# A change to a kernel

A Trainium2 kernel in raw Bass. Each change is traced through the code before it is run; then its result is given, and at the end why.

## The inputs

From the reference program:

~~~python
kernel_name = 'mk_adj_resnorm_d4_adj_r2_17e9ee'
~~~

The reference program's inputs, by name, type and shape:

~~~text
x: float32 [16, 512, 256]
adj: float32 [16, 512, 512]
L0_gnn_W1: float32 [256, 256]
L0_gnn_b1: float32 [256]
L0_gnn_W2: float32 [256, 256]
L0_gnn_b2: float32 [256]
L0_gnn_W3: float32 [256, 256]
L0_gnn_b3: float32 [256]
L1_gnn_W: float32 [256, 256]
L1_gnn_a: float32 [512, 1]
L2_gnn_W: float32 [256, 512]
L3_gnn_Wp: float32 [8, 256, 32]
L3_gnn_bp: float32 [8, 32]
L3_gnn_C: float32 [8, 32, 32]
~~~

## The kernel

This version passes the check below. Parts that the changes do not touch are left out, as marked.

~~~python
from contextlib import ExitStack
import concourse.bass as bass
from concourse import mybir
fp32 = mybir.dt.float32
f32r = mybir.dt.float32r
ALU = mybir.AluOpType
ACT = mybir.ActivationFunctionType
P = 128
NEG_INF = -9.0e15
ALPHA = 0.2
# ... lines 11 to 21 stand in the diff
        self.sem, self.names = sem, names
        self.place = {n: i + 1 for i, n in enumerate(names)}
        self.given = 0
    def at(self, name, graph):
        return graph * len(self.names) + self.place[name]
    def one(self, name):
        assert self.names[self.given % len(self.names)] == name, (name, self.names[self.given % len(self.names)])
        self.given += 1
        return 1
def build(nc, x, adj, W1, b1, W2, b2, W3, b3, gatW, gata, sageW, Wp, bp, C, out):
    B, N, F = x.shape
    T = N // P
    K = F // P
    H, _, DH = Wp.shape
    HT = P // DH
    with ExitStack() as ctx:
        def sb(name, shape, dt=fp32):
            return ctx.enter_context(nc.sbuf_tensor(name, shape, dt))
        def sem(name):
            return ctx.enter_context(nc.semaphore(name))
        adjN = sb("adjN", [P, T, N])
        adjF = [sb(f"adjF{i}", [P, T, N]) for i in range(2)]
        adjH = [sb(f"adjH{i}", [P, T, N], f32r) for i in range(2)]
        adjL = sb("adjL", [P, T, N], f32r)
        x0, x1, x2, x3 = (sb(f"x{i}", [P, T, F]) for i in range(4))
        xTH, xTL = sb("xTH", [P, K, N], f32r), sb("xTL", [P, K, N], f32r)
        sH, sL = sb("sH", [P, T, F], f32r), sb("sL", [P, T, F], f32r)
        E = sb("E", [P, T, N])
        pH, pL = sb("pH", [P, T, N], f32r), sb("pL", [P, T, N], f32r)
        zt_at = nc.sbuf_base
        zTH, zTL = sb("zTH", [P, K, N], f32r), sb("zTL", [P, K, N], f32r)
        A = sb("A", [P, T, F])
# ... lines 54 to 75 left out
        stage1 = adjF[1][:].rearrange("p t n -> p (t n)")
# ... lines 77 to 82 left out
        deg = [sb(f"deg{i}", [P, T]) for i in range(2)]
        rdeg = sb("rdeg", [P, T])
        wcol = sb("wcol", [P, T, 2])
        smax, nmax, ssum, rsum = (sb(n, [P, T]) for n in ("smax", "nmax", "ssum", "rsum"))
        stats = {s: sb(f"stats{s}", [P, T, 6]) for s in "FB"}
        mv = {s: sb(f"mv{s}", [P, T, 2]) for s in "FB"}
# ... lines 89 to 119 stand in the diff
        pool_turn, dve_turn = sem("pool_turn"), sem("dve_turn")
        raw_loaded, zeroed, w_split, w_moved, w_copied = (
            sem(n) for n in ("raw_loaded", "zeroed", "w_split", "w_moved", "w_copied"))
        RAW_LOADS = 4 + 1 + 1 + K + 3 + 1 + H
        SPREADS = 6 * 2
        SETUP_SPLITS = 15
        f_units = F_pe.names
        f_bank = {u: i % 3 for i, u in enumerate(f_units)}
        f_reader = {}
# ... lines 129 to 141 stand in the diff
            b_reader[u] = (B_act, u)
        b_reader["ag0"], b_reader["ag1"] = (B_dve, "u0"), (B_dve, "u1")
        def hold(eng, turn, events, name, graph):
            eng.wait_ge(events.sem, events.at(name, graph))
            eng.sem_inc(turn, 1)
        def f32(ap):
            return ap.bitcast(fp32)
        def walk(front, back, graph_f, graph_b):
            for step in ORDER:
                half, name = step.split(".", 1)
                if half == "F" and graph_f is not None:
                    front(name, graph_f[0], graph_f[1])
                if half == "B" and graph_b is not None:
# ... lines 155 to 164 left out
        def _(sp):
            def load_adj(b):
                sp.dma_start(adjN[:], adj[b].rearrange("(t p) m -> p t m", p=P)).then_inc(adj_loaded, 16)
            def load_x(b):
                sp.dma_start(x0[:], x[b].rearrange("(t p) f -> p t f", p=P)).then_inc(x_loaded, 16)
            for i, w in enumerate((W1, W2, W3, gatW)):
                sp.dma_start(rawW[:, i], w.rearrange("(k p) f -> p k f", p=P)).then_inc(raw_loaded, 16)
            sp.dma_start(rawSage, sageW.rearrange("(o p) f -> p o f", p=P)).then_inc(raw_loaded, 16)
            with nc.allow_non_contiguous_dma(reason="512 numbers, once"):
                sp.dma_start(rawaSK, gata.rearrange("(s p) o -> p (s o)", p=P)).then_inc(raw_loaded, 16)
            load_adj(0)
            load_x(0)
            for k in range(K):
                sp.dma_start(rawWp[:, k, :].rearrange("p (h j) -> p h j", j=DH),
                             Wp[:, k * P:(k + 1) * P, :].rearrange("h p j -> p h j")).then_inc(raw_loaded, 16)
            with nc.allow_non_contiguous_dma(reason="256 numbers each, once"):
                sp.dma_start(bias1[:], b1.rearrange("(k p) -> p k", p=P)).then_inc(raw_loaded, 16)
                sp.dma_start(bias2[:], b2.rearrange("(k p) -> p k", p=P)).then_inc(raw_loaded, 16)
                sp.dma_start(biasp[:], bp.rearrange("(k h) j -> (h j) k", k=K)).then_inc(raw_loaded, 16)
            sp.dma_start(bias3[:, 0, :], b3.rearrange("(o f) -> o f", o=1).broadcast_to([P, F])).then_inc(raw_loaded, 16)
            sp.wait_ge(zeroed, 1)
            for h in range(H):
                r = h % HT * DH
                sp.dma_start(rawC[r:r + DH, h // HT, r:r + DH], C[h]).then_inc(raw_loaded, 16)
            def front(name, b, p):
                if name == "s0.1":
# ... lines 191 to 198 stand in the diff
                    dst = rep[:].rearrange("p (k h) n -> p k h n", k=K)[s * DH:(s + 1) * DH, :, h, :]
                    sp.dma_start(f32(dst), f32(part[h * DH:(h + 1) * DH])).then_inc(heads_spread[h // 2], 16)
            def back(name, b, p):
                if name == "Xp1":
                    sp.wait_ge(B_dve.sem, B_dve.at("Xp1", b))
                    for h in (0, 1):
                        spread(repP, (XpH, XpL, XpH), h)
                if name == "Xc1":
                    sp.wait_ge(B_dve.sem, B_dve.at("Xc1", b))
                    for h in (0, 1):
                        spread(repC, (XcH, XcH, XcL), h)
# ... lines 210 to 217 stand in the diff
            with sp.Fori(1, B - 3, 2) as g:
                walk(front, back, (g + 1, 0), (g, 1))
                walk(front, back, (g + 2, 1), (g + 1, 0))
            last = B - 1
            def front_last(name, b, p):
                if b < last:
                    front(name, b, p)
            walk(front_last, back, (B - 2, 0), (B - 3, 1))
            walk(front_last, back, (B - 1, 1), (B - 2, 0))
            walk(front, back, None, (B - 1, 1))
            sp.wait_ge(out_stored, 16 * B)
            sp.sem_inc(pool_turn, 1)
        @block.gpsimd
        def _(pool):
            pool.memset(rawC, 0.0).then_inc(zeroed, 1)
            pool.memset(ident[:], 0.0).then_inc(zeroed, 1)
            pool.memset(mhalf[:], -0.5).then_inc(zeroed, 1)
            pool.wait_ge(zeroed, 3)
# ... lines 236 to 251 stand in the diff
                if name == "xT1":
                    pool.wait_ge(F_pe.sem, F_pe.at("xT1", b))
                    pool.tensor_tensor(x0[:], x0[:], bias3[:].broadcast_to([P, T, F]), ALU.add).then_inc(ev.sem, ev.one("xb"))
                if name == "aL":
# ... lines 256 to 282 stand in the diff
            def front(name, b, p):
                ev = F_act
                def psum(unit):
                    act.wait_ge(F_pe.sem, F_pe.at(unit, b))
# ... lines 287 to 293 stand in the diff
                        last.then_inc(ev.sem, ev.one("deg"))
                elif name[:2] in ("xT", "yT"):
                    k = int(name[2])
                    act.activation(xTH[:, k, :], psum(name)[:], ACT.Copy).then_inc(ev.sem, ev.one(name))
                elif name[0] == "s":
                    q = int(name[3])
                    act.activation(sH[:, 2 * q:2 * q + 2, :], psum(name)[:].rearrange("p (t f) -> p t f", t=2),
                                   ACT.Copy).then_inc(ev.sem, ev.one(name))
                elif name[:2] in ("a0", "a1"):
                    h = int(name[3])
                    if name == "a0.0":
                        act.wait_ge(ev.sem, ev.at("deg", b))
                    bank = psum(name)
                    if name[:2] == "a1":
# ... lines 308 to 313 stand in the diff
                elif name[0] == "z":
                    t = int(name[1])
                    bank = psum("bc")
                    if t == 0:
                        act.wait_ge(ev.sem, ev.at("wc", b))
                    act.activation(E[:, t, :], bank[:], ACT.Identity, bias=wcol[:, t, 1:2]).then_inc(ev.sem, ev.one(name))
                elif name[0] == "e":
                    t = int(name[1])
# ... lines 322 to 327 stand in the diff
                    act.wait_ge(F_dve.sem, F_dve.at("rs", b))
                    for j in range(2):
                        t = 2 * q + j
                        last = act.activation(sH[:, t, :], bank[:, j * F:(j + 1) * F], ACT.Copy, scale=rsum[:, t:t + 1])
                    last.then_inc(ev.sem, ev.one(name))
                elif name[:2] == "at":
                    q = int(name[2])
                    act.activation(E[:, q, :], psum(name)[:], ACT.Relu, scale=-1.0).then_inc(ev.sem, ev.one(f"r{q}"))
                    act.wait_ge(ev.sem, ev.at(f"r{q}", b))
                    act.activation(E[:, q, :], E[:, q, :], ACT.Exp, scale=-1.0).then_inc(ev.sem, ev.one(name))
            def back(name, b, p):
                ev = B_act
                def psum(unit):
                    act.wait_ge(B_pe.sem, B_pe.at(unit, b))
                    return BB[:, b_bank[unit], :]
                if name[:2] in ("zT", "vT"):
                    k = int(name[2])
                    act.activation(zTH[:, k, :], psum(name), ACT.Copy).then_inc(ev.sem, ev.one(name))
                elif name[0] in "GA" or name[:2] == "Xn":
                    q = int(name[-1])
                    dst = {"G": gH, "A": A, "X": XpN}[name[0]]
                    act.activation(dst[:, 2 * q:2 * q + 2, :], psum(name).rearrange("p (t f) -> p t f", t=2),
                                   ACT.Copy).then_inc(ev.sem, ev.one(name))
                elif name[:2] == "Xp":
                    g = int(name[2])
                    act.activation(XpH[:, g, :], psum(name), ACT.Identity, bias=biasp[:, g:g + 1]).then_inc(ev.sem, ev.one(name))
                elif name[:2] == "Xc":
                    g = int(name[2])
                    act.activation(XcH[:, g, :], psum(name), ACT.Copy).then_inc(ev.sem, ev.one(name))
                elif name[0] == "S":
                    i = int(name[1])
                    for j in range(2):
# ... lines 360 to 369 stand in the diff
            act.wait_ge(w_split, SETUP_SPLITS)
            graphs(act, front, back)
        @block.vector
        def _(dve):
            done = [0]
            def split(hi, lo, whole):
                dve.tensor_copy(hi, whole).then_inc(w_split, 1)
                done[0] += 1
                dve.wait_ge(w_split, done[0])
                dve.tensor_tensor(lo, whole, f32(hi), ALU.subtract).then_inc(w_split, 1)
                done[0] += 1
# ... lines 381 to 386 left out
            for part in range(2):
                for k in range(K):
                    if k == 0:
                        dve.wait_ge(w_moved, part + 1)
                    bank = FB[part][:, k * F:(k + 1) * F]
                    dve.tensor_copy(sgH[:, k, part * F:(part + 1) * F], bank).then_inc(w_copied, 1)
                dve.wait_ge(w_copied, 2 * part + 2)
                for k in range(K):
                    last = dve.tensor_tensor(sgL[:, k, part * F:(part + 1) * F], FB[part][:, k * F:(k + 1) * F],
# ... lines 396 to 399 left out
            split(cH[:], cL[:], FB[2][:, 0:K * P].rearrange("p (k f) -> p k f", k=K))
# ... lines 401 to 404 left out
            dve.tensor_copy(wa[:], BB[:, 1, 0:2 * K].rearrange("p (k s) -> p k s", k=K)).then_inc(w_split, 1)
            done[0] += 1
            dve.wait_ge(w_split, done[0])
# ... lines 408 to 427 stand in the diff
                    dve.wait_ge(F_act.sem, F_act.at(unit, b))
# ... lines 429 to 439 stand in the diff
                    q = int(name[3])
# ... lines 441 to 449 stand in the diff
                    rows = x0[:, 2 * q:2 * q + 2, :]
                    dve.wait_ge(F_pe.sem, F_pe.at(name, b))
                    if q == 0:
# ... lines 453 to 462 stand in the diff
                    dve.wait_ge(F_act.sem, F_act.at(name, b))
                    if t == 0:
                        dve.wait_ge(F_pool.sem, F_pool.at("mask", b))
                    dve.scalar_tensor_tensor(out=e, in0=e, scalar=ALPHA, in1=e, op0=ALU.mult, op1=ALU.max)\
                        .then_inc(ev.sem, ev.one(f"l{t}"))
                    hold(dve, dve_turn, ev, f"l{t}", b)
                    dve.tensor_tensor_reduce(out=e, in0=e, in1=f32(pH[:, t, :]), scale=1.0, scalar=-3.0e38, op0=ALU.add,
                                             op1=ALU.max, accum_out=smax[:, t:t + 1]).then_inc(ev.sem, ev.one(f"m{t}"))
                    dve.wait_ge(ev.sem, ev.at(f"m{t}", b))
# ... lines 472 to 483 stand in the diff
                    dve.wait_ge(F_act.sem, F_act.at(name, b))
                    for j in range(2):
                        t = 2 * q + j
                        last = dve.scalar_tensor_tensor(out=sL[:, t, :], in0=FB[f_bank[name]][:, j * F:(j + 1) * F],
                                                        scalar=rsum[:, t:t + 1], in1=f32(sH[:, t, :]),
                                                        op0=ALU.mult, op1=ALU.subtract)
                    last.then_inc(ev.sem, ev.one(name))
                elif name[:2] == "at":
                    q = int(name[2])
                    rows = x1[:, 2 * q:2 * q + 2, :]
                    dve.wait_ge(F_act.sem, F_act.at(name, b))
                    dve.scalar_tensor_tensor(out=E[:, q, :], in0=FB[f_bank[name]][:], scalar=0.0, in1=E[:, q, :],
                                             op0=ALU.max, op1=ALU.add).then_inc(ev.sem, ev.one(f"r{q}"))
# ... lines 497 to 512 stand in the diff
                ev = B_dve
                def low(dst, unit, hi):
                    dve.wait_ge(B_act.sem, B_act.at(unit, b))
                    bank = BB[:, b_bank[unit], :]
                    if len(dst.shape) == 3:
                        bank = bank.rearrange("p (t f) -> p t f", t=dst.shape[1])
                    dve.tensor_tensor(dst, bank, f32(hi), ALU.subtract).then_inc(ev.sem, ev.one(unit))
                if name == "zT0":
                    dve.wait_ge(F_act.sem, F_act.at("deg", b))
                    dve.tensor_scalar(rdeg[:], deg[p][:], DEG_EPS, None, ALU.max).then_inc(ev.sem, ev.one("rd0"))
                    dve.wait_ge(ev.sem, ev.at("rd0", b))
                    dve.reciprocal(rdeg[:], rdeg[:]).then_inc(ev.sem, ev.one("rdeg"))
                if name[:2] in ("zT", "vT"):
                    k = int(name[2])
                    low(zTL[:, k, :], name, zTH[:, k, :])
# ... lines 528 to 535 stand in the diff
                    for j in range(2):
                        t = 2 * q + j
                        last = dve.scalar_tensor_tensor(out=A[:, t, :], in0=bank[:, j * F:(j + 1) * F],
                                                        scalar=rdeg[:, t:t + 1], in1=A[:, t, :], op0=ALU.mult, op1=ALU.add)
                    last.then_inc(ev.sem, ev.one(f"u{q}"))
                    rows = x2[:, 2 * q:2 * q + 2, :]
# ... lines 542 to 551 stand in the diff
                    dve.scalar_tensor_tensor(out=XpL[:, g, :], in0=BB[:, b_bank[name], :], scalar=biasp[:, g:g + 1],
                                             in1=f32(XpH[:, g, :]), op0=ALU.add, op1=ALU.subtract)\
                        .then_inc(ev.sem, ev.one(name))
                elif name[:2] == "Xc":
                    g = int(name[2])
                    low(XcL[:, g, :], name, XcH[:, g, :])
                elif name[0] == "S":
                    i = int(name[1])
                    m = i % T
                    for j in range(2):
                        dve.wait_ge(B_pe.sem, B_pe.at(f"S{i}.{j}", b))
                        if i >= 2:
                            dve.wait_ge(B_pe.sem, B_pe.at(f"PV{i - 2}", b))
                        dve.tensor_tensor(attn[(2 * i + j) % 4][:], BB[:, 2 * j:2 * j + 2, :],
                                          adjF[p][:, m:m + 1, :].broadcast_to([P, 2, N]), ALU.mult)\
                            .then_inc(ev.sem, ev.one(f"S{i}.{j}"))
                elif name[0] == "T":
                    G = int(name[1])
                    dve.wait_ge(B_pe.sem, B_pe.at(name, b))
                    bank = BB[:, G, :].rearrange("p (t j k) -> p t j k", t=T, j=2)
                    for g in range(K):
                        f0 = g * P + G * 2 * DH
# ... lines 574 to 583 stand in the diff
            pe.wait_ge(zeroed, 4)
            pe.wait_ge(raw_loaded, 16 * RAW_LOADS)
            for part in range(2):
                for k in range(K):
                    for o in range(K):
                        last = pe.transpose(FB[part][:, k * F + o * P:k * F + (o + 1) * P],
                                            rawSage[:, o, part * F + k * P:part * F + (k + 1) * P], ident[:])
                last.then_inc(w_moved, 1)
            for g in range(K):
                last = pe.transpose(FB[2][:, g * P:(g + 1) * P], rawC[:, g, :], ident[:])
# ... lines 594 to 613 left out
            def front(name, b, p):
# ... lines 615 to 618 left out
                bank = FB[f_bank[name]]
# ... lines 620 to 622 left out
                elif not (isinstance(b, int) and b == 0):
                    before = [v for v in f_units if f_bank[v] == f_bank[name]][-1]
                    who, what = f_reader[before]
# ... lines 626 to 628 left out
                if name[:2] == "aT":
# ... lines 630 to 632 left out
                    for n in tt:
                        last = pe.transpose(bank[:, n * P:(n + 1) * P], tile(adjN, n, m), ident[:])
                elif name[:2] in ("xT", "yT"):
                    k = int(name[2])
# ... lines 637 to 643 stand in the diff
                elif name[0] == "s" or name[:2] == "wh":
                    q = int(name[-1])
                    l = 3 if name[0] == "w" else int(name[1])
                    if q == 0 and l < 3:
                        pe.wait_ge(F_dve.sem, F_dve.at(("xT1", "a0.1", "a1.1")[l], b))
                    for j in range(2):
                        t = 2 * q + j
                        last = product(bank[:, j * F:(j + 1) * F],
                                       [((tile(xTH, k, t), tile(xTL, k, t)), (wH[:, l, k, :], wL[:, l, k, :])) for k in range(K)])
                elif name[:2] in ("a0", "a1"):
                    h = int(name[3])
                    if h == 0:
                        pe.wait_ge(F_dve.sem, F_dve.at(f"s{name[1]}.1", b))
                        if name[1] == "0":
                            pe.wait_ge(F_dve.sem, F_dve.at("aL2", b))
                            pe.wait_ge(F_pool.sem, F_pool.at("aL3", b))
                    last = product(bank[:], [((tile(sH, m, h), tile(sL, m, h)), (adjH[p][:, m, :], adjL[:, m, :])) for m in tt])
                elif name[:2] == "a2":
                    q = int(name[3])
                    if q == 0:
                        pe.wait_ge(F_dve.sem, F_dve.at("s2.1", b))
                    for j in range(2):
                        n = 2 * q + j
                        last = product(bank[:, j * F:(j + 1) * F],
                                       [((tile(adjH[p], m, n), tile(adjL, m, n)), (sH[:, m, :], sL[:, m, :])) for m in tt])
                elif name == "wc":
                    pe.wait_ge(F_dve.sem, F_dve.at("yT1", b))
                    for t in tt:
                        last = product(bank[:, 2 * t:2 * t + 2],
                                       [((tile(xTH, k, t), tile(xTL, k, t)), (waH[:, k, :], waL[:, k, :])) for k in range(K)])
                elif name == "bc":
                    last = product(bank[:], [((wbH[:, k, :], wbL[:, k, :]), (xTH[:, k, :], xTL[:, k, :])) for k in range(K)])
                elif name[:2] == "at":
                    q = int(name[2])
                    if q == 0:
                        pe.wait_ge(F_dve.sem, F_dve.at("wh1", b))
                        pe.wait_ge(F_pool.sem, F_pool.at("pL3", b))
                    for j in range(2):
                        s = 2 * q + j
                        last = product(bank[:, j * F:(j + 1) * F],
                                       [((tile(pH, t, s), tile(pL, t, s)), (sH[:, t, :], sL[:, t, :])) for t in tt])
                last.then_inc(ev.sem, ev.one(name))
            def back(name, b, p):
                ev = B_pe
                def tile(a, k, t):
                    return a[:, k, t * P:(t + 1) * P]
                if name in b_units:
                    u = b_units.index(name)
                    bank = BB[:, b_bank[name], :]
                    if u >= 4:
                        who, what = b_reader[b_units[u - 4]]
                        pe.wait_ge(who.sem, who.at(what, b))
                    elif not (isinstance(b, int) and b == 0):
                        what = ("T0", "T1", "S7.1", "S7.1")[u]
                        pe.wait_ge(B_dve.sem, B_dve.at(what, b - 1))
                if name[:2] in ("zT", "vT"):
# ... lines 700 to 708 stand in the diff
                elif name[0] in "GA":
                    q = int(name[1])
                    if name == "G0":
                        pe.wait_ge(B_dve.sem, B_dve.at("zT1", b))
                    c0 = F if name[0] == "G" else 0
                    for j in range(2):
                        t = 2 * q + j
                        last = product(bank[:, j * F:(j + 1) * F],
                                       [((tile(zTH, k, t), tile(zTL, k, t)), (sgH[:, k, c0:c0 + F], sgL[:, k, c0:c0 + F]))
                                        for k in range(K)])
                elif name[:2] == "ag":
                    q = int(name[2])
                    if q == 0:
                        pe.wait_ge(B_dve.sem, B_dve.at("G1", b))
# ... lines 723 to 726 left out
                elif name[:2] == "Xp":
                    g = int(name[2])
                    if g == 0:
                        pe.wait_ge(B_dve.sem, B_dve.at("vT1", b))
                    last = product(bank, [((wpH[:, k, g * P:(g + 1) * P], wpL[:, k, g * P:(g + 1) * P]),
                                           (zTH[:, k, :], zTL[:, k, :])) for k in range(K)])
                elif name[:2] == "Xc":
                    g = int(name[2])
                    if g == 0:
                        pe.wait_ge(B_dve.sem, B_dve.at("Xp1", b))
# ... lines 737 to 744 left out
                elif name[0] == "S":
                    i = int(name[1])
                    G, m = divmod(i, T)
                    for j in range(2):
# ... lines 749 to 751 left out
                        else:
                            pe.wait_ge(B_dve.sem, B_dve.at(f"S{i - 1}.{j}", b))
# ... lines 754 to 759 left out
                        last.then_inc(ev.sem, ev.one(f"S{i}.{j}"))
                elif name[:2] == "PV":
                    i = int(name[2])
                    G, m = divmod(i, T)
                    if i == 0:
                        pe.wait_ge(B_act.sem, B_act.at("Xn1", b))
                    if i == T:
                        pe.wait_ge(B_act.sem, B_act.at("PV0", b))
                    pe.wait_ge(B_act.sem, B_act.at(f"S{i}.1", b))
# ... lines 769 to 775 left out
                elif name[0] == "T":
                    G = int(name[1])
                    if G == 0:
                        pe.wait_ge(B_dve.sem, B_dve.at("S7.1", b))
                    pe.wait_ge(B_act.sem, B_act.at(f"PV{G}", b))
# ... lines 781 to 802 left out
~~~

## The check

Each version is built for the chip and then run in the instruction-level simulator with its race detector on. The run must end, and the outputs must be finite and agree with the reference within bounds. A version can fail by a data race, a semaphore race, a deadlock, NaN or inf, wrong values, a read of memory that it has not written, or a refusal by the build. The simulator fills memory that was never written with NaN and refuses most reads of bytes that still belong to an earlier tile. The race detector takes semaphore waits and drains, with what follows from them, as order. Queue order serves between TensorE's matmuls and transposes, except in the row-tile case below; on another engine it does not order a compute instruction's write after an earlier compute instruction's read, whatever the distance. It also counts as data races, when nothing orders them, two engines on one PSUM bank and 32-partition quadrant, reads included; two matmuls from different row tiles of one tiling mode into one bank and quadrant; and two Pool instructions in which different Q7 cores both read or both write the same 16 partitions, the cores being counted from each operand's start partition. A wait on an engine's compute instruction covers its earlier compute instructions. Most reads of SBUF or PSUM bytes last written under another tensor's name are refused, padding included.

## Change 1, to the kernel above

~~~diff
--- before.py
+++ after.py
@@ -11,11 +11,11 @@
 LN_EPS = 1e-5
 DEG_EPS = 1e-6
 ORDER = """
-F.aT0 F.aT1 B.zT0 B.zT1 F.aT2 F.aT3 F.xT0 F.xT1 B.G0 B.G1 F.s0.0 F.s0.1 B.A0 B.A1 B.ag0 B.ag1 F.aL B.ln3
-F.a0.0 F.a0.1 B.vT0 B.vT1 F.s1.0 F.s1.1 B.Xp0 B.Xp1 F.a1.0 B.Xc0 B.Xc1 F.a1.1 B.Xn0 B.Xn1
-F.s2.0 F.s2.1 B.S0 F.a2.0 B.S1 F.a2.1 B.PV0 F.ln1 B.S2 B.PV1 F.yT0 F.yT1 B.S3 B.PV2 F.wc F.bc
-F.z0 F.z1 B.S4 B.PV3 F.z2 F.z3 F.e0 F.e1 B.S5 B.PV4 F.e2 F.e3 F.wh0 F.wh1 B.S6 B.PV5 F.at0 B.S7 B.PV6 F.at1
-F.ln2 B.PV7 B.T0 B.T1 B.ln4
+F.aT0 F.aT1 F.aT2 F.aT3 F.xT0 F.xT1 F.s0.0 B.zT0 B.zT1 F.s0.1 B.G0 B.G1 B.ag0 B.ag1 F.aL B.A0 B.n3.0 B.A1 B.n3.1
+F.a0.0 F.a0.1 B.vT0 B.vT1 F.s1.0 B.Xp0 F.s1.1 B.Xp1 F.a1.0 B.Xc0 B.Xc1 F.a1.1 B.Xn0 B.Xn1
+F.s2.0 B.S0 F.s2.1 B.S1 F.a2.0 B.PV0 F.n1.0 B.S2 F.a2.1 B.PV1 F.n1.1 B.S3 B.PV2 F.yT0 F.yT1 B.S4 B.PV3 F.wc F.bc
+F.z0 F.z1 B.S5 B.PV4 F.z2 F.z3 F.e0 F.e1 F.wh0 F.wh1 F.e2 F.e3 B.S6 B.PV5 F.rs F.at0 F.n2.0 B.S7 B.PV6 F.at1 F.n2.1
+B.PV7 B.T0 B.T1 B.n4.0 B.n4.1
 """.split()
 class Events:
     def __init__(self, sem, names):
@@ -89,31 +89,75 @@
         veps = {s: sb(f"veps{s}", [P, T]) for s in "FB"}
         nmean = {s: sb(f"nmean{s}", [P, T]) for s in "FB"}
         rstd = {s: sb(f"rstd{s}", [P, T]) for s in "FB"}
-        shift = {s: sb(f"shift{s}", [P, T]) for s in "FB"}
         mhalf = sb("mhalf", [P, T])
         FB = [ctx.enter_context(nc.psum_tensor(f"FB{i}", [P, 512], fp32)) for i in range(3)]
         BB = ctx.enter_context(nc.psum_tensor("BB", [P, 4, 512], fp32))
         PV = ctx.enter_context(nc.psum_tensor("PVb", [P, 512], fp32))
         tt = range(T)
-        F_pe = Events(sem("front_pe"), "aT0 aT1 aT2 aT3 xT0 xT1 s0.0 s0.1 a0.0 a0.1 s1.0 s1.1 a1.0 a1.1 s2.0 s2.1 "
-                      "a2.0 a2.1 yT0 yT1 wc bc wh0 wh1 at0 at1".split())
-        F_act = Events(sem("front_act"), "aT0 aT1 aT2 aT3 deg xT0 xT1 s0.0 s0.1 a0.0 a0.1 s1.0 s1.1 a1.0 a1.1 "
-                       "s2.0 s2.1 yT0 yT1 wc z0 z1 z2 z3 e0 e1 e2 e3 wh0 wh1 r0 at0 r1 at1".split())
-        F_dve = Events(sem("front_dve"),
-                       "aH0 aH1 aH2 aH3 xT0 xT1 s0.0 s0.1 aL0 aL2 h0.0 a0.0 h0.1 a0.1 s1.0 s1.1 h1.0 a1.0 h1.1 a1.1 "
-                       "s2.0 s2.1 a2.0 a2.1 bn1 mv1 ve1 yT0 yT1 "
-                       "l0 m0 n0 l1 m1 n1 l2 m2 n2 l3 m3 n3 pH0 pL0 pH1 pH2 pL2 pH3 "
-                       "rs wh0 wh1 r0 at0 r1 at1 bn2 mv2 ve2".split())
-        F_pool = Events(sem("front_pool"), "xb aL1 aL3 mask rstd1 shift1 ln1 pL1 pL3 rstd2 shift2 ln2".split())
-        B_pe = Events(sem("back_pe"), "zT0 zT1 G0 G1 A0 A1 ag0 ag1 vT0 vT1 Xp0 Xp1 Xc0 Xc1 Xn0 Xn1 "
-                      "S0.0 S0.1 S1.0 S1.1 PV0 S2.0 S2.1 PV1 S3.0 S3.1 PV2 S4.0 S4.1 PV3 S5.0 S5.1 PV4 "
-                      "S6.0 S6.1 PV5 S7.0 S7.1 PV6 PV7 T0 T1".split())
-        B_act = Events(sem("back_act"), ("zT0 zT1 G0 G1 A0 A1 vT0 vT1 Xp0 Xp1 Xc0 Xc1 Xn0 Xn1 "
-                       "S0.0 S0.1 S1.0 S1.1 S2.0 S2.1 S3.0 S3.1 S4.0 S4.1 PV0 S5.0 S5.1 S6.0 S6.1 S7.0 S7.1 "
-                       "PV1").split())
-        B_dve = Events(sem("back_dve"), ("rd0 rdeg zT0 zT1 G0 G1 u0 ag0 u1 ag1 bn3 mv3 ve3 vT0 vT1 Xp0 Xp1 Xc0 Xc1 "
-                       + " ".join(f"S{i}.{j}" for i in range(8) for j in range(2)) + " T0 T1 bn4 mv4 ve4").split())
-        B_pool = Events(sem("back_pool"), "rstd3 shift3 ln3 rstd4 shift4 ln4".split())
+        def signals(half, engine, table):
+            steps = [s_[2:] for s_ in ORDER if s_[0] == half]
+            return Events(sem(f"{'front' if half == 'F' else 'back'}_{engine}"),
+                          [e for s_ in steps for e in table(s_)])
+        def kind(step):
+            return step.rstrip("0123456789").rstrip(".") if "." in step else step.rstrip("0123456789")
+        def f_pe_signals(s_):
+            return [s_] if kind(s_) in ("aT", "xT", "s0", "s1", "s2", "a0", "a1", "a2", "yT", "wc", "bc", "wh", "at") else []
+        def f_act_signals(s_):
+            k = kind(s_)
+            if k == "aT":
+                return [s_, "h" + s_] + (["deg"] if s_ == "aT3" else [])
+            if k in ("xT", "s0", "s1", "s2", "yT", "wc", "z", "wh"):
+                return [s_]
+            if k in ("a0", "a1"):
+                return [s_, "h" + s_]
+            if k == "e":
+                return [s_, "h" + s_]
+            return [f"r{s_[-1]}", s_] if k == "at" else []
+        def f_dve_signals(s_):
+            k = kind(s_)
+            if k in ("xT", "s0", "s1", "s2", "a0", "a1", "a2", "yT", "wh", "rs"):
+                return [s_]
+            if k == "aL":
+                return ["aL0", "aL2"]
+            if k in ("n1", "n2"):
+                return [x_ + s_[1:] for x_ in ("bn", "mv", "ve")]
+            if k == "z":
+                return [x_ + s_[1] for x_ in "lmn"]
+            if k == "e":
+                return [f"pL{s_[1]}"] if s_ in ("e0", "e2") else []
+            return [f"r{s_[-1]}", s_] if k == "at" else []
+        def f_pool_signals(s_):
+            return {"xT1": ["xb"], "aL": ["aL1", "aL3", "mask"], "e1": ["pL1"], "e3": ["pL3"]}.get(
+                s_, [f"rstd{s_[1:]}", f"ln{s_[1:]}"] if kind(s_) in ("n1", "n2") else [])
+        def b_pe_signals(s_):
+            k = kind(s_)
+            return [f"{s_}.{j}" for j in range(2)] if k == "S" else [] if k in ("n3", "n4") else [s_]
+        def b_act_signals(s_):
+            k = kind(s_)
+            if k == "S":
+                return [f"{s_}.{j}" for j in range(2)]
+            if k == "PV":
+                return {"PV3": ["PV0"], "PV7": ["PV1"]}.get(s_, [])
+            return [] if k in ("ag", "n3", "n4", "T") else [s_]
+        def b_dve_signals(s_):
+            k = kind(s_)
+            if k == "S":
+                return [f"{s_}.{j}" for j in range(2)]
+            if k in ("n3", "n4"):
+                return [x_ + s_[1:] for x_ in ("bn", "mv", "ve")]
+            if k == "ag":
+                return []
+            if k == "A":
+                return [f"u{s_[1]}", f"ag{s_[1]}"]
+            if k in ("PV", "Xn"):
+                return []
+            return (["rd0", "rdeg"] if s_ == "zT0" else []) + [s_]
+        def b_pool_signals(s_):
+            return [f"rstd{s_[1:]}", f"ln{s_[1:]}"] if kind(s_) in ("n3", "n4") else []
+        F_pe, F_act = signals("F", "pe", f_pe_signals), signals("F", "act", f_act_signals)
+        F_dve, F_pool = signals("F", "dve", f_dve_signals), signals("F", "pool", f_pool_signals)
+        B_pe, B_act = signals("B", "pe", b_pe_signals), signals("B", "act", b_act_signals)
+        B_dve, B_pool = signals("B", "dve", b_dve_signals), signals("B", "pool", b_pool_signals)
         adj_loaded, x_loaded = sem("adj_loaded"), sem("x_loaded")
         heads_spread = [sem("heads_spread01"), sem("heads_spread23")]
         out_stored = sem("out_stored")
@@ -129,13 +173,13 @@
         for u in f_units:
             f_reader[u] = (F_dve, u)
         for m in tt:
-            f_reader[f"aT{m}"] = (F_act, f"aT{m}")
+            f_reader[f"aT{m}"] = (F_act, f"haT{m}")
         for l in range(2):
             for h in range(K):
                 f_reader[f"a{l}.{h}"] = (F_act, f"a{l}.{h}")
         f_reader["wc"], f_reader["bc"] = (F_act, "wc"), (F_act, "z3")
         f_reader["at0"], f_reader["at1"] = (F_dve, "r0"), (F_dve, "r1")
-        b_units = B_pe.names[:16]
+        b_units = [n for n in B_pe.names if n[0] not in "SPT"]
         b_bank = {u: i % 4 for i, u in enumerate(b_units)}
         b_reader = {u: (B_dve, u) for u in b_units}
         for u in ("A0", "A1", "Xn0", "Xn1"):
@@ -191,8 +235,8 @@
                     sp.wait_ge(F_pe.sem, F_pe.at("aT3", b))
                     sp.wait_ge(F_act.sem, F_act.at("deg", b))
                     load_adj(b + 1)
-                if name == "ln1":
-                    sp.wait_ge(F_pool.sem, F_pool.at("ln1", b))
+                if name == "n1.1":
+                    sp.wait_ge(F_pool.sem, F_pool.at("ln1.1", b))
                     load_x(b + 1)
             def spread(rep, slots, h):
                 for s, part in enumerate(slots):
@@ -210,8 +254,8 @@
                     for h in (2, 3):
                         spread(repP, (XpH, XpL, XpH), h)
                         spread(repC, (XcH, XcH, XcL), h)
-                if name == "ln4":
-                    sp.wait_ge(B_pool.sem, B_pool.at("ln4", b))
+                if name == "n4.1":
+                    sp.wait_ge(B_pool.sem, B_pool.at("ln4.1", b))
                     sp.dma_start(out[b].rearrange("(t p) f -> p t f", p=P), x3[:]).then_inc(out_stored, 16)
             walk(front, back, (0, 0), None)
             walk(front, back, (1, 1), (0, 0))
@@ -236,16 +280,17 @@
             pool.affine_select(out=ident[:], in_=ident[:], compare_op=ALU.not_equal, fill=1.0, base=0,
                                pattern=[[-1, P]], channel_multiplier=1).then_inc(zeroed, 1)
             pool.wait_ge(raw_loaded, 16 * RAW_LOADS)
-            def norm(ev, s, i, src, dst, b):
+            def norm(ev, s, step, src, dst, b):
+                i, q = step[1:], int(step[-1])
                 vec = F_dve if s == "F" else B_dve
+                half = slice(2 * q, 2 * q + 2)
                 pool.wait_ge(vec.sem, vec.at(f"ve{i}", b))
-                pool.tensor_tensor(rstd[s][:], veps[s][:], mhalf[:], ALU.pow).then_inc(ev.sem, ev.one(f"rstd{i}"))
-                pool.wait_ge(ev.sem, ev.at(f"rstd{i}", b))
-                pool.tensor_tensor(shift[s][:], nmean[s][:], rstd[s][:], ALU.mult).then_inc(ev.sem, ev.one(f"shift{i}"))
-                hold(pool, pool_turn, ev, f"shift{i}", b)
-                for t in tt:
-                    last = pool.tensor_scalar(dst[:, t, :], src[:, t, :], rstd[s][:, t:t + 1], shift[s][:, t:t + 1],
-                                              ALU.mult, ALU.add)
+                pool.tensor_tensor(rstd[s][:, half], veps[s][:, half], mhalf[:, half], ALU.pow)\
+                    .then_inc(ev.sem, ev.one(f"rstd{i}"))
+                hold(pool, pool_turn, ev, f"rstd{i}", b)
+                for t in (2 * q, 2 * q + 1):
+                    last = pool.tensor_scalar(dst[:, t, :], src[:, t, :], nmean[s][:, t:t + 1], rstd[s][:, t:t + 1],
+                                              ALU.add, ALU.mult)
                 last.then_inc(ev.sem, ev.one(f"ln{i}"))
             def front(name, b, p):
                 ev = F_pool
@@ -256,27 +301,27 @@
                     if not (isinstance(b, int) and b == 0):
                         pool.wait_ge(B_pe.sem, B_pe.at("ag1", b - 1))
                     for m in (1, 3):
-                        pool.wait_ge(F_dve.sem, F_dve.at(f"aH{m}", b))
+                        pool.wait_ge(F_act.sem, F_act.at(f"haT{m}", b))
                         pool.tensor_tensor(adjL[:, m, :], adjF[p][:, m, :], f32(adjH[p][:, m, :]),
                                            ALU.subtract).then_inc(ev.sem, ev.one(f"aL{m}"))
                     for t in tt:
                         last = pool.tensor_scalar(pH[:, t, :], adjF[p][:, t, :], 0.5, NEG_INF, ALU.is_le, ALU.mult)
                     last.then_inc(ev.sem, ev.one("mask"))
-                if name == "ln1":
-                    norm(ev, "F", 1, x0, x1, b)
+                if name[:2] == "n1":
+                    norm(ev, "F", name, x0, x1, b)
                 if name in ("e1", "e3"):
                     t = int(name[1])
-                    pool.wait_ge(F_dve.sem, F_dve.at(f"pH{t}", b))
+                    pool.wait_ge(F_act.sem, F_act.at(f"he{t}", b))
                     pool.tensor_tensor(pL[:, t, :], E[:, t, :], f32(pH[:, t, :]), ALU.subtract).then_inc(ev.sem, ev.one(f"pL{t}"))
-                if name == "ln2":
-                    norm(ev, "F", 2, x1, x2, b)
+                if name[:2] == "n2":
+                    norm(ev, "F", name, x1, x2, b)
             def back(name, b, p):
-                if name == "ln3":
-                    if not (isinstance(b, int) and b == 0):
+                if name[:2] == "n3":
+                    if not (isinstance(b, int) and b == 0) and name == "n3.0":
                         pool.wait_ge(out_stored, 16 * b)
-                    norm(B_pool, "B", 3, x2, x3, b)
-                if name == "ln4":
-                    norm(B_pool, "B", 4, x3, x3, b)
+                    norm(B_pool, "B", name, x2, x3, b)
+                if name[:2] == "n4":
+                    norm(B_pool, "B", name, x3, x3, b)
             graphs(pool, front, back)
         @block.scalar
         def _(act):
@@ -287,7 +332,9 @@
                     return FB[f_bank[unit]]
                 if name[:2] == "aT":
                     m = int(name[2])
-                    act.activation(adjF[p][:, m, :], psum(name)[:], ACT.Copy).then_inc(ev.sem, ev.one(name))
+                    bank = psum(name)
+                    act.activation(adjF[p][:, m, :], bank[:], ACT.Copy).then_inc(ev.sem, ev.one(name))
+                    act.activation(adjH[p][:, m, :], bank[:], ACT.Copy).then_inc(ev.sem, ev.one("h" + name))
                     if name == "aT3":
                         for n in tt:
                             last = act.activation(E[:, n, :], adjN[:, n, :], ACT.Copy, accum_out=deg[p][:, n:n + 1])
@@ -308,6 +355,8 @@
                         act.wait_ge(F_dve.sem, F_dve.at(f"a0.{h}", b))
                     act.activation(E[:, h, :], bank[:], ACT.Relu, bias=(bias1, bias2)[int(name[1])][:, h:h + 1])\
                         .then_inc(ev.sem, ev.one(name))
+                    act.wait_ge(ev.sem, ev.at(name, b))
+                    act.activation(xTH[:, h, :], E[:, h, :], ACT.Copy).then_inc(ev.sem, ev.one("h" + name))
                 elif name == "wc":
                     act.activation(wcol[:], psum("wc")[:, 0:2 * T].rearrange("p (t c) -> p t c", c=2), ACT.Copy)\
                         .then_inc(ev.sem, ev.one("wc"))
@@ -322,6 +371,8 @@
                     act.wait_ge(F_dve.sem, F_dve.at(f"n{t}", b))
                     act.activation(E[:, t, :], E[:, t, :], ACT.Exp, bias=nmax[:, t:t + 1],
                                    accum_out=ssum[:, t:t + 1]).then_inc(ev.sem, ev.one(name))
+                    act.wait_ge(ev.sem, ev.at(name, b))
+                    act.activation(pH[:, t, :], E[:, t, :], ACT.Copy).then_inc(ev.sem, ev.one("h" + name))
                 elif name[:2] == "wh":
                     q = int(name[2])
                     bank = psum(name)
@@ -360,10 +411,8 @@
                         act.wait_ge(B_dve.sem, B_dve.at(f"S{i}.{j}", b))
                         a = attn[(2 * i + j) % 4]
                         act.activation(a[:], a[:], ACT.Tanh).then_inc(ev.sem, ev.one(f"S{i}.{j}"))
-                    if i == 4:
-                        relu_out(0, b)
-                elif name == "PV7":
-                    relu_out(1, b)
+                if name in ("PV3", "PV7"):
+                    relu_out(int(name == "PV7"), b)
             def relu_out(G, b):
                 act.wait_ge(B_pe.sem, B_pe.at(("PV3", "PV7")[G], b))
                 act.activation(pvR[:, G, :], PV[:], ACT.Relu).then_inc(B_act.sem, B_act.one(f"PV{G}"))
@@ -408,20 +457,23 @@
             split(waH[:], waL[:], wa[:])
             split(wbH[:], wbL[:], wa[:, :, 0:1].broadcast_to([P, K, P]))
             assert done[0] == SETUP_SPLITS, done[0]
-            def stats_of(s, x_, tiles):
+            def moments(ev, s, step, rows, written, b):
+                i, q = step[1:], int(step[-1])
+                tiles = (2 * q, 2 * q + 1)
+                half = slice(2 * q, 2 * q + 2)
+                dve.wait_ge(ev.sem, ev.at(written, b))
                 for t in tiles:
-                    last = dve.bn_stats(stats[s][:, t, :], x_[:, t, :])
-                return last
-            def moments(ev, s, i, b):
+                    last = dve.bn_stats(stats[s][:, t, :], rows[:, t, :])
+                last.then_inc(ev.sem, ev.one(f"bn{i}"))
                 hold(dve, dve_turn, ev, f"bn{i}", b)
-                for t in tt:
+                for t in tiles:
                     last = dve.bn_aggr(mv[s][:, t, :], stats[s][:, t, :])
                 last.then_inc(ev.sem, ev.one(f"mv{i}"))
-                if i == 3 and not (isinstance(b, int) and b == 0):
-                    dve.wait_ge(B_pool.sem, B_pool.at("shift4", b - 1))
+                if step[:2] == "n3" and not (isinstance(b, int) and b == 0):
+                    dve.wait_ge(B_pool.sem, B_pool.at(f"ln4.{q}", b - 1))
                 dve.wait_ge(ev.sem, ev.at(f"mv{i}", b))
-                dve.tensor_scalar(veps[s][:], mv[s][:, :, 1], LN_EPS, None, ALU.add)
-                dve.tensor_scalar(nmean[s][:], mv[s][:, :, 0], -1.0, None, ALU.mult).then_inc(ev.sem, ev.one(f"ve{i}"))
+                dve.tensor_scalar(veps[s][:, half], mv[s][:, half, 1], LN_EPS, None, ALU.add)
+                dve.tensor_scalar(nmean[s][:, half], mv[s][:, half, 0], -1.0, None, ALU.mult).then_inc(ev.sem, ev.one(f"ve{i}"))
             def front(name, b, p):
                 ev = F_dve
                 def low(dst, unit, hi, name_=None):
@@ -429,11 +481,7 @@
                     dve.tensor_tensor(dst, FB[f_bank[unit]][:].rearrange("p (t f) -> p t f", t=dst.shape[1])
                                       if len(dst.shape) == 3 else FB[f_bank[unit]][:], f32(hi),
                                       ALU.subtract).then_inc(ev.sem, ev.one(unit))
-                if name[:2] == "aT":
-                    m = int(name[2])
-                    dve.wait_ge(F_act.sem, F_act.at(name, b))
-                    dve.tensor_copy(adjH[p][:, m, :], adjF[p][:, m, :]).then_inc(ev.sem, ev.one(f"aH{m}"))
-                elif name[:2] in ("xT", "yT"):
+                if name[:2] in ("xT", "yT"):
                     k = int(name[2])
                     low(xTL[:, k, :], name, xTH[:, k, :])
                 elif name[0] == "s":
@@ -441,9 +489,7 @@
                     low(sL[:, 2 * q:2 * q + 2, :], name, sH[:, 2 * q:2 * q + 2, :])
                 elif name[:2] in ("a0", "a1"):
                     h = int(name[3])
-                    dve.wait_ge(F_act.sem, F_act.at(name, b))
-                    dve.tensor_copy(xTH[:, h, :], E[:, h, :]).then_inc(ev.sem, ev.one("h" + name[1:]))
-                    dve.wait_ge(ev.sem, ev.at("h" + name[1:], b))
+                    dve.wait_ge(F_act.sem, F_act.at("h" + name, b))
                     dve.tensor_tensor(xTL[:, h, :], E[:, h, :], f32(xTH[:, h, :]), ALU.subtract).then_inc(ev.sem, ev.one(name))
                 elif name[:2] == "a2":
                     q = int(name[3])
@@ -453,10 +499,8 @@
                         dve.wait_ge(F_pool.sem, F_pool.at("xb", b))
                     dve.tensor_tensor(rows, FB[f_bank[name]][:].rearrange("p (t f) -> p t f", t=2), rows, ALU.add)\
                         .then_inc(ev.sem, ev.one(name))
-                elif name == "ln1":
-                    dve.wait_ge(ev.sem, ev.at("a2.1", b))
-                    stats_of("F", x0, tt).then_inc(ev.sem, ev.one("bn1"))
-                    moments(ev, "F", 1, b)
+                elif name[:2] == "n1":
+                    moments(ev, "F", name, x0, f"a2.{name[-1]}", b)
                 elif name[0] == "z":
                     t = int(name[1])
                     e = E[:, t, :]
@@ -472,12 +516,12 @@
                     dve.tensor_scalar(nmax[:, t:t + 1], smax[:, t:t + 1], -1.0, None, ALU.mult).then_inc(ev.sem, ev.one(f"n{t}"))
                 elif name[0] == "e":
                     t = int(name[1])
-                    dve.wait_ge(F_act.sem, F_act.at(name, b))
-                    dve.tensor_copy(pH[:, t, :], E[:, t, :]).then_inc(ev.sem, ev.one(f"pH{t}"))
                     if t % 2 == 0:
-                        dve.wait_ge(ev.sem, ev.at(f"pH{t}", b))
+                        dve.wait_ge(F_act.sem, F_act.at("h" + name, b))
                         dve.tensor_tensor(pL[:, t, :], E[:, t, :], f32(pH[:, t, :]), ALU.subtract).then_inc(ev.sem, ev.one(f"pL{t}"))
-                    if t == T - 1:
+                elif name == "rs":
+                    if True:
+                        dve.wait_ge(F_act.sem, F_act.at("e3", b))
                         dve.reciprocal(rsum[:], ssum[:]).then_inc(ev.sem, ev.one("rs"))
                 elif name[:2] == "wh":
                     q = int(name[2])
@@ -497,16 +541,13 @@
                     dve.wait_ge(ev.sem, ev.at(f"r{q}", b))
                     dve.scalar_tensor_tensor(out=rows, in0=E[:, q, :].rearrange("p (t f) -> p t f", t=2), scalar=-1.0,
                                              in1=rows, op0=ALU.add, op1=ALU.add).then_inc(ev.sem, ev.one(name))
-                elif name == "ln2":
-                    dve.wait_ge(ev.sem, ev.at("at1", b))
-                    stats_of("F", x1, tt).then_inc(ev.sem, ev.one("bn2"))
-                    moments(ev, "F", 2, b)
+                elif name[:2] == "n2":
+                    moments(ev, "F", name, x1, f"at{name[-1]}", b)
                 elif name == "aL":
                     if not (isinstance(b, int) and b == 0):
                         dve.wait_ge(B_pe.sem, B_pe.at("ag1", b - 1))
                     for m in (0, 2):
-                        if m == 0:
-                            dve.wait_ge(ev.sem, ev.at("aH3", b))
+                        dve.wait_ge(F_act.sem, F_act.at(f"haT{m}", b))
                         dve.tensor_tensor(adjL[:, m, :], adjF[p][:, m, :], f32(adjH[p][:, m, :]), ALU.subtract)\
                             .then_inc(ev.sem, ev.one(f"aL{m}"))
             def back(name, b, p):
@@ -528,8 +569,9 @@
                 elif name[0] == "G":
                     q = int(name[1])
                     low(gL[:, 2 * q:2 * q + 2, :], name, gH[:, 2 * q:2 * q + 2, :])
-                elif name[:2] == "ag":
-                    q = int(name[2])
+                elif name in ("A0", "A1"):
+                    q = int(name[1])
+                    name = f"ag{q}"
                     bank = BB[:, b_bank[name], :]
                     dve.wait_ge(B_act.sem, B_act.at(f"A{q}", b))
                     dve.wait_ge(B_pe.sem, B_pe.at(name, b))
@@ -542,10 +584,8 @@
                     dve.wait_ge(ev.sem, ev.at(f"u{q}", b))
                     dve.scalar_tensor_tensor(out=rows, in0=A[:, 2 * q:2 * q + 2, :], scalar=0.0, in1=rows,
                                              op0=ALU.max, op1=ALU.add).then_inc(ev.sem, ev.one(name))
-                elif name == "ln3":
-                    dve.wait_ge(ev.sem, ev.at("ag1", b))
-                    stats_of("B", x2, tt).then_inc(ev.sem, ev.one("bn3"))
-                    moments(ev, "B", 3, b)
+                elif name[:2] == "n3":
+                    moments(ev, "B", name, x2, f"ag{name[-1]}", b)
                 elif name[:2] == "Xp":
                     g = int(name[2])
                     dve.wait_ge(B_act.sem, B_act.at(name, b))
@@ -574,10 +614,8 @@
                         rows = x3[:, :, f0:f0 + 2 * DH].rearrange("p t (j d) -> p t j d", j=2)
                         last = dve.tensor_tensor(rows, bank[:, :, :, g * DH:(g + 1) * DH], rows, ALU.add)
                     last.then_inc(ev.sem, ev.one(name))
-                elif name == "ln4":
-                    dve.wait_ge(ev.sem, ev.at("T1", b))
-                    stats_of("B", x3, tt).then_inc(ev.sem, ev.one("bn4"))
-                    moments(ev, "B", 4, b)
+                elif name[:2] == "n4":
+                    moments(ev, "B", name, x3, "T1", b)
             graphs(dve, front, back)
         @block.tensor
         def _(pe):
@@ -637,7 +675,7 @@
                     if k == 0 and name[0] == "x":
                         pe.wait_ge(x_loaded, 16 * b + 16)
                     if k == 0 and name[0] == "y":
-                        pe.wait_ge(F_pool.sem, F_pool.at("ln1", b))
+                        pe.wait_ge(F_pool.sem, F_pool.at("ln1.1", b))
                     src = x0 if name[0] == "x" else x1
                     for n in tt:
                         last = pe.transpose(bank[:, n * P:(n + 1) * P], tile(src, n, k), ident[:])
@@ -700,9 +738,9 @@
                     k = int(name[2])
                     if k == 0:
                         if name[0] == "z":
-                            pe.wait_ge(F_pool.sem, F_pool.at("ln2", b))
+                            pe.wait_ge(F_pool.sem, F_pool.at("ln2.1", b))
                         else:
-                            pe.wait_ge(B_pool.sem, B_pool.at("ln3", b))
+                            pe.wait_ge(B_pool.sem, B_pool.at("ln3.1", b))
                     src = x2 if name[0] == "z" else x3
                     for n in tt:
                         last = pe.transpose(bank[:, n * P:(n + 1) * P], tile(src, n, k), ident[:])
~~~

### Trace

1. The hunks in order.
 - ORDER: a2, n1–n3 and A steps, among others, are re-sequenced, norms are split in halves, `F.rs` is a step, and `F.wh0 F.wh1` now precede `F.e2 F.e3`.
 - `shift` is dropped; eight Events lists are generated from ORDER.
 - `f_reader[aT]` becomes `haT`; `b_units` is filtered from `B_pe.names`.
 - SP waits move to `ln1.1` and `ln4.1`.
 - Pool `norm` works on tile pairs, with nmean and rstd as scalars; Pool aL and e1/e3 wait on ACT's `haT`/`he`.
 - ACT writes adjH, xTH and pH itself; `relu_out` moves to steps PV3/PV7.
 - DVE: `moments` by halves, the hi copies removed, `rs` in its own branch, ag sums run at A0/A1.
 - PE waits on `ln1.1`, `ln2.1`, `ln3.1`.

2. Names against `one()`. Does any generated list disagree with the issue order? `kind("s0.0")` gives "s0" and `kind("aT3")` gives "aT". ACT gives aT0, haT0, …, aT3, haT3, deg, matching `[s_, "h" + s_] + ["deg"]`. ACT a0.0 gives a0.0, ha0.0; e0 gives e0, he0; at0 gives r0, at0. DVE z0 gives l0, m0, n0; e0 and e2 give pL0 and pL2; n1.0 gives bn1.0, mv1.0, ve1.0. DVE A0 gives u0 and ag0, as the table says. Pool gives xb; aL1, aL3, mask; rstd, ln. All match, so the assertion holds for these.

3. Banks. F_pe keeps 26 units in the old sequence, so `i % 3` is as before. b_units is zT0 zT1 G0 G1 ag0 ag1 A0 A1 vT0 vT1 Xp0 Xp1 Xc0 Xc1 Xn0 Xn1, sixteen names. Now ag0 is in bank 0 and A0 in bank 2. vT0 waits on unit u-4 = ag0, whose reader is `(B_dve, "u0")`; Xp0 waits on A0's reader on ACT. The release follows the new places.

4. ACT's new adjH write. PE's ag of graph b-2 reads adjH[p]; ACT has since waited on `B_pe.at("PV7")` of b-2 in `relu_out`, which covers PE's earlier reads. The second ACT read of the bank is released by `haT`. Closed.

5. ACT's new xTH write at a0.h, a1.h. PE's s-step reads precede the a-step on PE, and `psum(name)` waits for the a unit. DVE's read of xTH for xT is covered through PE's wait on xT1 before s0.0. For a1, `act.wait_ge(F_dve.sem, F_dve.at(f"a0.{h}", b))` covers DVE's a0 subtraction. The E-to-xTH dependency has `act.wait_ge(ev.sem, ev.at(name, b))`. Closed.

6. Norm halves. Pool waits on ve, then rstd through `hold`, and reads columns of half q only. `(x + nmean) * rstd` equals the old `x*rstd + nmean*rstd` up to rounding. Back n3 writes veps/nmean after `ln4.{q}` of b-1. No fault on these lines.

7. The `rs` step: who waits on it, and where? ACT, in the wh branch, has the unchanged line `act.wait_ge(F_dve.sem, F_dve.at("rs", b))` before it scales by `rsum`. DVE has `dve.wait_ge(F_act.sem, F_act.at("e3", b))` before `dve.reciprocal(rsum[:], ssum[:])`, since ssum column 3 comes from ACT's Exp of e3. Can ACT reach e3 before it waits on rs?

8. Each engine's stream by ORDER, from graph 0:
 - ACT: z0 z1 z2 z3, e0 he0, e1 he1, wh0, wh1, e2 he2, e3 he3, …, r0.
 - DVE: l0…n3, pL0 (at e0), wh0, wh1, pL2 (at e2), rs, r0.
 - PE: wh0, wh1, at0.
 
 ACT arrives at wh0 after he1. PE's wh0 can be there, so `psum("wh0")` passes. Next ACT waits for F_dve to reach the place of "rs". In the F_dve list the names after pL0 are wh0, wh1, pL2, rs, so four more increments are due.

9. DVE after pL0 goes to wh0, whose line is `dve.wait_ge(F_act.sem, F_act.at(name, b))`, the ACT wh0 event. ACT gives that event only after its rs wait. Even past it, DVE's rs needs F_act's e3, placed after wh0 and wh1 on ACT. So ACT wh0 waits for DVE rs, DVE wh0 waits for ACT wh0, and rs needs ACT e3 behind wh0. Could another engine raise front_dve? Only DVE uses `F_dve.one`; `hold` raises only `pool_turn` or `dve_turn`. Could an old value satisfy the wait? For graph 0 the semaphore starts below that place and has had no later increments. The cycle is closed. In the old ORDER `F.e2 F.e3 F.wh0 F.wh1` put e3, with rs, ahead of wh0, so the same lines worked.

10. Remaining places. At aT3 of graph b ACT overwrites E for `deg`. The old ORDER had B.zT0(b-1) before it, so ACT had waited through B_pe zT0 and Pool's ln2 on DVE's at1(b-1). Now zT0 comes after aT3. PE's aT1 waits only on `r1`, which precedes the at1 instruction that reads `E[:, 1, :]`. On the printed lines that is a possible write-after-read race, but it needs graph 1, which ACT does not reach. The pH copy by ACT comes after `n{t}`, covering DVE's mask read in `m{t}`; that one is ordered.

11. PV0 on ACT at step PV3: PE's PV4 waits on it, and ACT's PV3 step precedes its S5, which PV5 needs. No cycle there.

12. Weighing. The circle at wh0 is met in the first walk, `walk(front, back, (0, 0), None)`, and on every schedule, because it depends only on program order and counts. The E race is only reached in a later walk. A hang is forecast: ACT stuck on rs, DVE stuck on wh0, PE and Pool behind them.

Verdict before the run: it deadlocks (chance of passing: 2 in 100).

### Result

The version deadlocked.

~~~text
DeadlockException: Deadlock detected!
simulate(): machine quiescent with 19 timeline(s) still parked — deadlock:
  core 0 I-1846: parked on SemWait { wait: SyncWait { sync_type: semaphore, id: 101, ant_name: Some("front_act"), wait_mode: sem_ge_imm, wait_value: Some(37), wait_reg: None }, receive_overhead_ns: 7 }
  core 0 I-3544: parked on SemWait { wait: SyncWait { sync_type: semaphore, id: 102, ant_name: Some("front_dve"), wait_mode: sem_ge_imm, wait_value: Some(39), wait_reg: None }, receive_overhead_ns: 12 }
  core 0 I-387: parked on SemWait { wait: SyncWait { sync_type: semaphore, id: 101, ant_name: Some("front_act"), wait_mode: sem_ge_imm, wait_value: Some(42), wait_reg: None }, receive_overhead_ns: 35 }
[cut]
~~~

## Trying a fix

Steps 7 to 9: front_act 37 is DVE's wait for wh0; 42 is Pool's for he3; front_dve 39 is PE's for wh1. ACT's wait, 41, is cut. Moving e2, e3 and rs before wh0 also puts pL2 before wh1. Step 10's E race needs a wait on at1.

~~~diff
--- before.py
+++ after.py
@@ -15,5 +15,5 @@
 F.a0.0 F.a0.1 B.vT0 B.vT1 F.s1.0 B.Xp0 F.s1.1 B.Xp1 F.a1.0 B.Xc0 B.Xc1 F.a1.1 B.Xn0 B.Xn1
 F.s2.0 B.S0 F.s2.1 B.S1 F.a2.0 B.PV0 F.n1.0 B.S2 F.a2.1 B.PV1 F.n1.1 B.S3 B.PV2 F.yT0 F.yT1 B.S4 B.PV3 F.wc F.bc
-F.z0 F.z1 B.S5 B.PV4 F.z2 F.z3 F.e0 F.e1 F.wh0 F.wh1 F.e2 F.e3 B.S6 B.PV5 F.rs F.at0 F.n2.0 B.S7 B.PV6 F.at1 F.n2.1
+F.z0 F.z1 B.S5 B.PV4 F.z2 F.z3 F.e0 F.e1 F.e2 F.e3 F.rs F.wh0 F.wh1 B.S6 B.PV5 F.at0 F.n2.0 B.S7 B.PV6 F.at1 F.n2.1
 B.PV7 B.T0 B.T1 B.n4.0 B.n4.1
 """.split()
@@ -337,4 +337,6 @@
                     act.activation(adjH[p][:, m, :], bank[:], ACT.Copy).then_inc(ev.sem, ev.one("h" + name))
                     if name == "aT3":
+                        if not (isinstance(b, int) and b == 0):
+                            act.wait_ge(F_dve.sem, F_dve.at("at1", b - 1))
                         for n in tt:
                             last = act.activation(E[:, n, :], adjN[:, n, :], ACT.Copy, accum_out=deg[p][:, n:n + 1])
~~~

ACT now gives e3 before it waits for rs, and DVE gives rs before it waits for wh0, so the circle is open. The event lists follow ORDER, and the PE units keep their sequence and banks. The at1 wait looks back to an earlier walk and closes no cycle. The risk lies in the left-out lines and in later walks that the hang hid; a pass is likelier than not. Chance of passing: 77 in 100.

The patched version passed the check.

The run confirms that the circle is gone and that the check passes; the patched version was not run on a chip. It gives up part of the change: the wh steps no longer run between e1 and e2. A separate scaling step behind rs, in the wh branches of ACT and DVE, is another place to mend. No run tested either hunk alone, so the need for the at1 wait rests on the code.

## Why change 1 failed

The deciding rule, from the code, is that each engine's steps follow ORDER and a wait blocks all that stands behind it. Before the change, e3 ahead of wh0 kept rs reachable. A chip would hang too: the Trainium skill's page "Debugging Trainium Hangs" lists unsatisfiable semaphore waits as a cause.

The rule behind step 10's possible race, from the check, is that a write after another engine's read needs a wait reaching that read. `B.zT0` ahead of aT3 had supplied it for E.

The trace in hindsight. Steps 7 to 9 decided the case and hold.

Step 10 holds as a reading of the printed lines: the bank's release at `r1` does not cover the later read of E. The failing run could not show it, since graph 1 is never reached. The patched version closes it with `act.wait_ge(F_dve.sem, F_dve.at("at1", b - 1))` before the deg copies.

The trace left out one consequence of step 8's stream. On DVE, pL2 had come after wh1, while PE's at0 reads pL and waits on DVE only for wh1. Opening the circle without restoring that cover would have left the read of `pL[:, 2, :]` unordered; in the patched version pL2 comes first again.

To carry over. When a shared step order is rearranged, lay out each engine's new stream and check that every signal a step waits for is produced without needing a later step of that same engine. Then check that each wait still covers the earlier work that it used to cover.
